# A change to a kernel

A Trainium2 kernel in raw Bass. Each change is traced through the code before it is run; then its result is given, and at the end why.

## The inputs

The reference program's inputs, by name, type and shape:

~~~text
x: float32 [16, 112, 256]
ctx_1024: float32 [16, 375, 256]
mask_BxSxS2_ik0: int32 [16, 112, 375]
L0_attn_w_qkv: float32 [256, 768]
L0_attn_w_out: float32 [256, 256]
L0_attn_pos_bias: float32 [44, 16]
L0_attn_scale_embed: float32 [44, 16]
L0_attn_if_gain: float32 [16]
L0_xattn_wq: float32 [256, 1024]
L0_xattn_wk: float32 [256, 1024]
L0_xattn_wv: float32 [256, 1024]
L0_xattn_wo: float32 [1024, 256]
L0_xattn_bo: float32 [256]
L0_xattn_w1: float32 [256, 1024]
L0_xattn_b1: float32 [1024]
L0_xattn_w2: float32 [1024, 256]
L0_xattn_b2: float32 [256]
L0_xattn_ln1_g: float32 [256]
L0_xattn_ln1_b: float32 [256]
L0_xattn_ln2_g: float32 [256]
L0_xattn_ln2_b: float32 [256]
L0_ffn_W_up: float32 [64, 1024]
L0_ffn_A_up: float32 [64, 64, 32]
L0_ffn_B_up: float32 [64, 64, 32]
L0_ffn_scale_up: float32 [1]
L0_ffn_bias_up: float32 [4096]
L0_ffn_W_down: float32 [64, 4096]
L0_ffn_A_down: float32 [64, 32, 64]
L0_ffn_B_down: float32 [64, 32, 64]
L0_ffn_scale_down: float32 [1]
L0_ffn_bias_down: float32 [1024]
L1_attn_A: float32 [128, 128]
L1_attn_B_w: float32 [128, 256]
L1_attn_B_b: float32 [128]
L1_attn_C_w: float32 [256, 128]
L1_attn_C_b: float32 [256]
L1_attn_D_w: float32 [256, 256]
L1_attn_D_b: float32 [256]
L1_attn_s_w1: float32 [128, 256]
L1_attn_s_b1: float32 [128]
L1_attn_s_w2: float32 [128, 128]
L1_attn_s_b2: float32 [128]
L1_attn_g_w: float32 [256, 256]
L1_attn_g_b: float32 [256]
L1_xattn_Wq: float32 [256, 256]
L1_xattn_Wk: float32 [256, 256]
L1_xattn_Wv: float32 [256, 256]
L1_ffn_Wg: float32 [16, 256]
L1_ffn_We_gate: float32 [16, 128, 256]
L1_ffn_We_up: float32 [16, 128, 256]
L1_ffn_We_down: float32 [16, 256, 128]
L1_ffn_Ws_gate: float32 [512, 256]
L1_ffn_Ws_up: float32 [512, 256]
L1_ffn_Ws_down: float32 [256, 512]
L1_ffn_Wsg: float32 [1, 256]
L2_attn_Wl: float32 [256, 256]
L2_attn_Wr: float32 [256, 256]
L2_attn_att_l: float32 [1, 32]
L2_attn_att_r: float32 [1, 32]
L2_attn_Wf: float32 [256, 256]
L2_attn_ln_gamma: float32 [256]
L2_attn_ln_beta: float32 [256]
L2_xattn_Wq: float32 [256, 256]
L2_xattn_bq: float32 [256]
L2_xattn_Wk: float32 [256, 256]
L2_xattn_bk: float32 [256]
L2_xattn_Wv: float32 [256, 256]
L2_xattn_bv: float32 [256]
L2_xattn_qn_scale: float32 [256]
L2_xattn_qn_bias: float32 [256]
L2_xattn_kn_scale: float32 [256]
L2_xattn_kn_bias: float32 [256]
L2_xattn_vn_scale: float32 [256]
L2_xattn_vn_bias: float32 [256]
L2_xattn_Wo: float32 [256, 256]
L2_xattn_bo: float32 [256]
L2_ffn_router_w: float32 [8, 256]
L2_ffn_router_b: float32 [8]
L2_ffn_w1: float32 [8, 2048, 256]
L2_ffn_b1: float32 [8, 2048]
L2_ffn_w2: float32 [8, 256, 1024]
L2_ffn_b2: float32 [8, 256]
L3_attn_ln1_g: float32 [256]
L3_attn_ln1_b: float32 [256]
L3_attn_ln2_g: float32 [256]
L3_attn_ln2_b: float32 [256]
L3_attn_ca_sub_w: float32 [2, 768, 256]
L3_attn_ca_Wl_w: float32 [1, 2]
L3_attn_ca_W_w: float32 [768, 256]
L3_attn_ca_B_w: float32 [768, 256]
L3_attn_ca_sub_b: float32 [2, 768]
L3_attn_ca_Wl_b: float32 [1, 2]
L3_attn_ca_W_b: float32 [768]
L3_attn_ca_B_b: float32 [768]
L3_attn_cp_sub_w: float32 [2, 256, 256]
L3_attn_cp_Wl_w: float32 [1, 2]
L3_attn_cp_W_w: float32 [256, 256]
L3_attn_cp_B_w: float32 [256, 256]
L3_attn_cp_sub_b: float32 [2, 256]
L3_attn_cp_Wl_b: float32 [1, 2]
L3_attn_cp_W_b: float32 [256]
L3_attn_cp_B_b: float32 [256]
L3_attn_cf_sub_w: float32 [2, 1024, 256]
L3_attn_cf_Wl_w: float32 [1, 2]
L3_attn_cf_W_w: float32 [1024, 256]
L3_attn_cf_B_w: float32 [1024, 256]
L3_attn_cf_sub_b: float32 [2, 1024]
L3_attn_cf_Wl_b: float32 [1, 2]
L3_attn_cf_W_b: float32 [1024]
L3_attn_cf_B_b: float32 [1024]
L3_attn_cm_sub_w: float32 [2, 256, 1024]
L3_attn_cm_Wl_w: float32 [1, 2]
L3_attn_cm_W_w: float32 [256, 1024]
L3_attn_cm_B_w: float32 [256, 1024]
L3_attn_cm_sub_b: float32 [2, 256]
L3_attn_cm_Wl_b: float32 [1, 2]
L3_attn_cm_W_b: float32 [256]
L3_attn_cm_B_b: float32 [256]
L3_xattn_Wq: float32 [256, 256]
L3_xattn_bq: float32 [256]
L3_xattn_Wk: float32 [256, 256]
L3_xattn_bk: float32 [256]
L3_xattn_Wv: float32 [256, 256]
L3_xattn_bv: float32 [256]
L3_xattn_Wo: float32 [256, 256]
L3_xattn_bo: float32 [256]
L3_ffn_W_fc: float32 [1024, 256]
L3_ffn_ln_w: float32 [1024]
L3_ffn_ln_b: float32 [1024]
L3_ffn_W_proj: float32 [256, 1024]
~~~

## The kernel

This version passes the check below. Parts that the changes do not touch are left out, as marked.

~~~python
from contextlib import ExitStack
import concourse.bass as bass
from concourse import mybir
from concourse.alu_op_type import AluOpType as ALU
F32 = mybir.dt.float32
I32 = mybir.dt.int32
U32 = mybir.dt.uint32
ACT = mybir.ActivationFunctionType
AX = mybir.AxisListType
NB, T, D = 16, 112, 256
S = 375
ST, SP_ = 3, 125
U = 4
NCH = NB // U
N4 = U * T
KD = D // 128
# ... lines 17 to 19 left out
        self.sem = core.semaphore(name)
        self.offset, self.per = {}, 0
# ... lines 22 to 26 left out
    def step(self, step, u=0):
        at, count = self.offset[step]
        assert u < count and self.raised % self.per == at + u, (step, u, self.raised)
        self.raised += 1
        return self.sem
    def at(self, c, step, u=0):
        at, count = self.offset[step]
        assert u < count
        return c * self.per + (at + u + 1)
# ... lines 36 to 53 left out
        self.ps = stack.enter_context(nc.psum_tensor("ps", [128, 8, 512], F32))
# ... lines 55 to 70 left out
        self.t, self.at, self.loads = core.arena[i], 0, []
# ... lines 72 to 96 left out
def norm_vector(core, dve, norm, first=U, stop=NB):
# ... lines 98 to 110 left out
def norm_pool(core, norm, first=U, stop=NB):
# ... lines 112 to 117 left out
def twice_vector(core, dve, norm, twice, first=U, stop=NB):
# ... lines 119 to 124 left out
def twice_pool(core, twice, first=U, stop=NB):
# ... lines 126 to 144 left out
    def __init__(self, core, run, name, rows_=T, eps=EPS, parts=1, units=U):
        self.core, self.rows, self.eps, self.parts, self.units = core, rows_, eps, parts, units
# ... lines 147 to 173 left out
class L0Banded:
# ... lines 175 to 177 left out
    HK = H // KD
# ... lines 179 to 198 left out
    def build(self, core, run):
        nc, ps, H, HD, HK, J, NEAR, PAD, GD, NG = core.nc, core.ps, self.H, self.HD, self.HK, self.J, self.NEAR, self.PAD, self.GD, self.NG
# ... lines 201 to 314 left out
        def _(dve):
# ... lines 316 to 347 left out
            def biased(c, g):
# ... lines 349 to 354 left out
                dve.wait_ge(pe_g.sem, pe_g.at(c, "turned", g))
# ... lines 356 to 359 left out
                    dve.wait_ge(ve_g.sem, ve_g.at(c, "biased", NG - 1))
# ... lines 361 to 425 left out
            def turned(c):
                for b in range(KD):
                    act.wait_ge(pe_x.sem, pe_x.at(c, "xT", b))
                    nc.scalar.copy(xT[:, b], ps[:, 6 + b, 0:N4]).then_inc(ac_x.step("xT", b), 1)
# ... lines 430 to 483 left out
        def _(ten):
# ... lines 485 to 510 left out
            def back(c, g):
# ... lines 512 to 514 left out
                    ten.wait_ge(ve_g.sem, ve_g.at(c, "biased", g - 2))
                elif c:
                    ten.wait_ge(ve_g.sem, ve_g.at(c - 1, "biased", NG - 2 + g))
# ... lines 518 to 601 left out
    I = H * E
# ... lines 603 to 615 left out
        nc, d, ps, H, E, I, W = core.nc, core.dram, core.ps, self.H, self.E, self.I, self.W
# ... lines 617 to 643 left out
        bank = lambda i: 2 * ((i + 2) % 4)
# ... lines 645 to 896 left out
        self.sem = core.semaphore(name)
        self.count = {n: k + 1 for k, n in enumerate(numbers)}
        self.raised = 0
    def step(self, n):
        self.raised += 1
        assert self.count[n] == self.raised, (n, self.raised)
        return self.sem
    def at(self, n):
        return self.count[n]
class L0Kron:
    name = "L0_ffn"
    E, K = 64, 2
    R = NB * T // 4
    G = R // 2
    I, F = 32, 64
# ... lines 912 to 922 left out
        n, E, I, F = self.name + "_", self.E, self.I, self.F
# ... lines 924 to 936 left out
    def build(self, core, run):
        nc, d, ps, sb = core.nc, core.dram, core.ps, run.sbuf
        G, E, K, I, F, P, R, CG, C, CHUNKS, RING = self.G, self.E, self.K, self.I, self.F, self.P, self.R, self.CG, self.C, self.CHUNKS, self.RING
# ... lines 940 to 965 left out
        pe_t, ve_t = Turns(core, "tensor_turn", range(count)), Turns(core, "vector_turn", range(count))
# ... lines 967 to 973 left out
        def _(sp):
            run.prefetch(sp)
            sp.wait_ge(ve.sem, ve.at(NCH - 1, "kept", U - 1))
# ... lines 977 to 982 left out
            def store(q, s):
                dst = y_rows.rearrange("(g d r) (o n) -> r d o g n", d=2, r=2, n=I)
                pairs = slice(s * CG // 4, (s + 1) * CG // 4)
                sp.wait_ge(ve_t.sem, ve_t.at(first[f"z{q}"] + 2 * s + 1))
# ... lines 987 to 1008 left out
        def _(dve):
            def normalise(c):
                for u in range(U):
                    normed(core, xn[:, u], U * c + u).then_inc(ve.step("xn", u), 1)
                for u in range(U):
                    normed(core, core.y[0:T, U * c + u, :], U * c + u).then_inc(ve.step("kept", u), 1)
# ... lines 1015 to 1032 left out
                nc.vector.tensor_copy(at[:, :, :].rearrange("p k n -> p n k"), which[:, :, 0:K]).then_inc(ve_r.step("at"), 1)
# ... lines 1034 to 1048 left out
            def turned(name, i):
                n = first[name]
                dve.wait_ge(pe_t.sem, pe_t.at(n))
                nc.vector.tensor_copy(hots[i % 2][:, 0, :], ps[:, even(n), 0:4 * CG]).then_inc(ve_t.step(n), 1)
            def gathered_up(name, t):
                n = first[name] + t
                dve.wait_ge(pe_t.sem, pe_t.at(n))
                nc.vector.tensor_copy(table[:, :, 4 * t:4 * t + 4].rearrange("p g s -> p s g"),
                                      ps[:, even(n), 0:4 * CG].rearrange("p (s g) -> p s g", s=4)).then_inc(ve_t.step(n), 1)
            def gathered_dn(name, t):
                n = first[name] + t
                dve.wait_ge(pe_t.sem, pe_t.at(n))
                nc.vector.tensor_copy(table.rearrange("p g (k s) -> p k s g", k=K)[:, :, 2 * t:2 * t + 2, :],
                                      ps[:, even(n), 0:4 * CG].rearrange("p (k s g) -> p k s g", k=K, s=2)).then_inc(ve_t.step(n), 1)
            def inner(name, q):
                for t in range(INNER):
                    n, g = first[name] + t, q * CG + 16 * t
                    dve.wait_ge(pe_t.sem, pe_t.at(n))
                    nc.vector.tensor_copy(flat[:, g * F:(g + 8) * F], ps[:, even(n), :]).then_inc(ve_t.step(n), 1)
            def outward(name, q):
                for t in range(INNER):
                    n, g = first[name] + t, q * CG + 16 * t
                    dve.wait_ge(pe_t.sem, pe_t.at(n))
                    nc.vector.scalar_tensor_tensor(out=h[:, g:g + 16, :], in0=ps[:, even(n):even(n) + 2, :].rearrange("p b (g f) -> p (b g) f", f=F), scalar=self.scale_up,
                                                   in1=self.bias_up.unsqueeze(1).to_broadcast([128, 16, F]), op0=ALU.mult, op1=ALU.add).then_inc(ve_t.step(n), 1)
            def sums(name):
                n = first[name]
                dve.wait_ge(pe_t.sem, pe_t.at(n))
                nc.vector.tensor_copy(lgT[:, 0, :], ps[:, even(n), 0:CG]).then_inc(ve_t.step(n), 1)
            def logits(name):
                n = first[name]
                dve.wait_ge(pe_t.sem, pe_t.at(n))
                nc.vector.tensor_copy(lgd[:, :, :].rearrange("p c e -> p (c e)"), ps[0:P, even(n), 0:C * E]).then_inc(ve_t.step(n), 1)
                dve.wait_ge(ve_t.sem, ve_t.at(n))
            def ended(name, q):
                for t in range(LAST):
# ... lines 1085 to 1093 left out
                    ins.then_inc(ve_t.step(n), 1)
# ... lines 1095 to 1151 left out
        def _(act):
# ... lines 1153 to 1162 left out
            def turned(name, i):
                n = first[name]
                act.wait_ge(pe_t.sem, pe_t.at(n))
                nc.scalar.copy(hots[i % 2][:, 1, :], ps[:, even(n) + 1, 0:4 * CG]).then_inc(ac_t.step(n), 1)
# ... lines 1167 to 1181 left out
            def gelu(name, q):
                for t in range(INNER):
                    n, g = first[name] + t, q * CG + 16 * t
                    act.wait_ge(ve_t.sem, ve_t.at(n))
# ... lines 1186 to 1225 left out
        def _(ten):
# ... lines 1227 to 1241 left out
            def banks_free(n):
                if n >= RING:
                    ten.wait_ge(ve_t.sem, ve_t.at(n - RING))
                    if n - RING in by_scalar:
                        ten.wait_ge(ac_t.sem, ac_t.at(n - RING))
            def turned(name, i):
                n = first[name]
                banks_free(n)
                ten.wait_ge(ve_r.sem, ve_r.at(i, "weighted"))
                for w in range(2):
                    for k in range(K):
                        for c in range(C):
                            r = c % 2
                            at = (r * K + k) * CG + c // 2 * P
                            for half in range(2):
                                ins = nc.tensor.matmul(ps[half * E:(half + 1) * E, even(n) + w, at:at + P], spread[:, w, k * C + c, :], core.ident[0:P, 0:P], start=True, stop=True)
                ins.then_inc(pe_t.step(n), 1)
            def gather_up(name, i, w):
                for t in range(GATHER):
                    n = first[name] + t
                    banks_free(n)
                    if t == 0:
                        ten.wait_ge(ve_t.sem, ve_t.at(first[f"t_up{i}"]))
# ... lines 1265 to 1273 left out
            def gather_dn(name, i, w):
                for t in range(GATHER):
                    n = first[name] + t
                    banks_free(n)
                    if t == 0:
                        ten.wait_ge(ve_t.sem, ve_t.at(first[f"t_dn{i}"]))
# ... lines 1280 to 1289 left out
            def table_kept(name):
                n = first[name] + GATHER - 1
                ten.wait_ge(ve_t.sem, ve_t.at(n))
# ... lines 1293 to 1329 left out
            def logits(name, of):
                n = first[name]
                banks_free(n)
                ten.wait_ge(ve_t.sem, ve_t.at(first[of]))
# ... lines 1334 to 1390 left out
class Mlp:
    H = 1024
    HK = H // 128
    def build(self, core, run):
        nc, ps, HK = core.nc, core.ps, self.HK
# ... lines 1396 to 1399 left out
        pe_t, pe_u, pe_o = Progress(core, "tensor_yT", ("yT", KD)), Progress(core, "tensor_up", ("up", HK)), Progress(core, "tensor_out", "out")
# ... lines 1401 to 1520 left out
class L1State:
# ... lines 1522 to 1541 left out
    def build(self, core, run):
        nc, ps, DIST = core.nc, core.ps, self.DIST
# ... lines 1544 to 1548 left out
        squared, squares = core.semaphore("squared"), core.semaphore("squares")
# ... lines 1550 to 1681 left out
class L1Cross:
# ... lines 1683 to 1688 left out
    def build(self, core, run):
        nc, d, ps, sb = core.nc, core.dram, core.ps, run.sbuf
# ... lines 1691 to 1694 left out
        kept, e = sb("kept", [T, 2, S]), sb("e", [T, 3, S])
# ... lines 1696 to 1699 left out
        per = lambda eng, n: Progress(core, eng + "_" + n, (n, 1))
        pe_x, pe_q, pe_e, pe_p, pe_a, pe_o = (per("tensor", n) for n in ("xT", "qT", "e", "pT", "ac", "out"))
        ac_x, ac_q, ac_e, ac_p, ac_a = (per("scalar", n) for n in ("xT", "qT", "exp", "pT", "acT"))
        ve_x, ve_k, ve_m, ve_r, ve_o, ve_s = (per("vector", n) for n in ("xn", "kept", "masked", "rden", "out", "stats"))
# ... lines 1704 to 1740 left out
        def _(dve):
# ... lines 1742 to 1747 left out
            def masked(n):
                dve.wait_ge(pe_e.sem, pe_e.at(n, "e"))
                dve.wait_ge(po_k.sem, po_k.at(n, "keep"))
                nc.vector.tensor_tensor(kept[:, n % 2], ps[0:T, n % 2, 0:S], keep[:, n % 2], ALU.mult).then_inc(ve_k.step("kept"), 1)
# ... lines 1752 to 1754 left out
                dve.wait_ge(ve_k.sem, ve_k.at(n, "kept"))
                nc.vector.tensor_tensor_reduce(e[:, n % 3], kept[:, n % 2], low[:, n % 2], -1.0, 3e38, ALU.add, ALU.min,
# ... lines 1757 to 1791 left out
            def turned(n):
                if n >= 2:
                    act.wait_ge(pe_q.sem, pe_q.at(n - 2, "qT"))
                act.wait_ge(pe_x.sem, pe_x.at(n, "xT"))
                nc.scalar.copy(xT[:, n % 2], ps[:, XT, 0:KD * T]).then_inc(ac_x.step("xT"), 1)
# ... lines 1797 to 1830 left out
        def _(ten):
# ... lines 1832 to 1845 left out
            def scores(n):
                ten.wait_ge(ac_q.sem, ac_q.at(n, "qT"))
                ten.wait_ge(ctxT_in[n % RK], (n // RK + 1) * DMA)
                if n >= 2:
                    ten.wait_ge(ve_k.sem, ve_k.at(n - 2, "kept"))
# ... lines 1851 to 1902 left out
class Experts:
    K = 2
    TS = 128
# ... lines 1906 to 1920 left out
    def build(self, core, run):
        self.next_begin(core, run)
        nc, d, ps, E, K, TS, HM, NT, R = core.nc, core.dram, core.ps, self.E, self.K, self.TS, self.HM, self.NT, self.R
        WU, WD, XR, HR, YR, LAG = self.WU, self.WD, self.XR, self.HR, self.YR, self.LAG
        sb, block = run.sbuf, run.block
        rows_in = core.scratch("rows_in", [NB * T, D])
        rows_out = core.scratch("rows_out", [K * NB * T + NT * TS, D])
# ... lines 1928 to 1930 left out
        at, number = sb("at", [T, K, NB]), sb("number", [T, K, NB])
        hot, goes = sb("hot", [T, K, E, NB]), sb("goes", [T, E, NB])
        chain, upto, earlier = sb("chain", [T, E, NB]), sb("upto", [T, E, NB]), sb("earlier", [T, E, NB])
        rank, first, place, tmp = sb("rank", [T, E]), sb("first", [T, E]), sb("place", [T, E, NB]), sb("tmp", [T, K, E, NB])
        slot, slot_i, tile_i, spot_i = sb("slot", [T, K, NB]), *(sb(n, [T, K, NB], I32) for n in ("slot_i", "tile_i", "spot_i"))
        wide_spots, tiles_of = sb("spots", [128, K, NB, TS]), sb("tiles_of", [T, K, NB, NT])
        spots = wide_spots[0:T]
        fresh, again, nowhere = (sb(n, [128, NT]) for n in ("fresh", "again", "nowhere"))
        source, dest = sb("source", [128, NT], U32), sb("dest", [128, NT], U32)
        s, e2, rden = sb("s", [T, K, NB]), sb("e2", [T, NB]), sb("rden", [T, NB])
        J = -(-NB * T // TS)
        more, tiles, tiles_w, ended = sb("more", [E, J]), sb("tiles", [E, 1]), sb("tiles_w", [E, 128]), sb("ended", [E, NT])
        table_f, table = sb("table_f", [1, NT]), sb("table", [1, NT], I32)
        XO = XR - self.XS
        xs, xsT = sb("xs", [128, XO, D]), sb("xsT", [128, 2, KD, TS])
        more_xs = wide_spots[:, :, :, :].rearrange("p k n s -> p (k n s)").rearrange("p (n d) -> p n d", d=D)
        xs_at = lambda i: xs[:, i % XR, :] if i % XR < XO else more_xs[:, i % XR - XO, :]
        silu, hT, ys = sb("silu", [128, 2, TS]), sb("hT", [128, HR, HM, TS]), sb("ys", [128, YR, D])
# ... lines 1949 to 1954 left out
        per = lambda eng, n, c=1: Progress(core, eng + "_" + n, (n, c))
# ... lines 1956 to 1958 left out
        ve_p = Progress(core, "vector_place", ("at", 1), ("hot", K), ("goes", 1), ("upto", 1), ("earlier", 1), ("gap", 1), ("more", 1), ("tiles", 1), ("wide", 1),
                        ("rank", 1), ("ended", 1), ("first", 1), ("place", 1), ("tmp", K), ("slot", K), ("slot_i", 1), ("tile_i", 1), ("spot_i", 1))
        ve_o = Progress(core, "vector_spots", ("tiles", 1), ("numbers", 1), ("spots", 1))
        ve_b = Progress(core, "vector_table", ("table_f", 1), ("table", 1))
        ve_i = Progress(core, "vector_index", ("fresh", 1), ("again", 1), ("source", 1), ("nowhere", 1), ("dest", 1))
        ve_s = Progress(core, "vector_share", ("den", 1), ("s1", 1), ("s2", 1))
# ... lines 1965 to 1971 stand in the diff
            def up_weights(i):
                e = sp.value_load(table[0:1, i:i + 1], min_val=0, max_val=E - 1)
                sp.dma_start(self.up_at(i % WU), d[self.name + "_up"][bass.ds(e, 1)].rearrange("a p n -> p (a n)")).then_inc(fed_u[i % WU], DMA)
            def down_weights(i):
                e = sp.value_load(table[0:1, i:i + 1], min_val=0, max_val=E - 1)
# ... lines 1977 to 1988 left out
            for i in range(NT):
                if self.joined:
                    if i + WU < NT:
                        sp.wait_ge(made.sem, made.at(i, "ys"))
                        up_weights(i + WU)
                    continue
                if i + WU < NT:
                    sp.wait_ge(ve_h.sem, ve_h.at(i, "h", HM - 1))
                    up_weights(i + WU)
                if i >= LAG and i - LAG + WD < NT:
                    sp.wait_ge(made.sem, made.at(i - LAG, "ys"))
                    down_weights(i - LAG + WD)
            for w in range(YR):
                sp.wait_ge(stored[w], DMA * len(range(w, NT, YR)))
# ... lines 2003 to 2007 left out
        def _(pool):
            def gather(i):
                if i >= XR:
                    pool.wait_ge(pe_t.sem, pe_t.at(i - XR, "xsT"))
                nc.gpsimd.indirect_dma_start(out=xs_at(i), out_offset=None, in_=rows_in[:, :],
                                             in_offset=bass.IndirectOffsetOnAxis(ap=source[:, i:i + 1], axis=0)).then_inc(gathered[i % XR], DMA)
            def scatter(i):
                pool.wait_ge(made.sem, made.at(i, "ys"))
                nc.gpsimd.indirect_dma_start(out=rows_out[:, :], out_offset=bass.IndirectOffsetOnAxis(ap=dest[:, i:i + 1], axis=0),
                                             in_=ys[:, i % YR, :], in_offset=None).then_inc(stored[i % YR], DMA)
# ... lines 2018 to 2020 left out
            nc.gpsimd.memset(chain[:, :, 0:1], 0.0).then_inc(marked, 1)
            pool.wait_ge(run.arrived, run.loads)
            for k in range(K):
                nc.gpsimd.tensor_scalar(number[:, k], self.token, float(k * NB * T + 1), None, ALU.add).then_inc(po_n.step("number", k), 1)
            self.next_pool(core, run, pool)
# ... lines 2026 to 2031 stand in the diff
                if i + XR - 1 < NT:
                    gather(i + XR - 1)
                if i >= LAG:
                    scatter(i - LAG)
            for i in range(NT - LAG, NT):
# ... lines 2037 to 2040 left out
        def _(dve):
# ... lines 2042 to 2054 left out
            nc.vector.tensor_copy(at[:, :, :].rearrange("p k n -> p n k"), which[:, :, 0:K]).then_inc(ve_p.step("at"), 1)
            dve.wait_ge(run.arrived, run.loads)
            dve.wait_ge(ve_p.sem, ve_p.at(0, "at"))
# ... lines 2058 to 2067 left out
            nc.vector.tensor_tensor(earlier[:, :, :], upto[:, :, :], goes[:, :, :], ALU.subtract).then_inc(ve_p.step("earlier"), 1)
# ... lines 2069 to 2077 left out
            nc.vector.tensor_scalar(ended[:, :], self.iota[0:E, 0:NT], ps[0:E, 5, 0:1], None, ALU.is_ge).then_inc(ve_p.step("ended"), 1)
            dve.wait_ge(ve_p.sem, ve_p.at(0, "rank"))
            nc.vector.scalar_tensor_tensor(out=first[:, :], in0=ps[0:T, 6, 0:E], scalar=float(TS), in1=rank[:, :], op0=ALU.mult, op1=ALU.add).then_inc(ve_p.step("first"), 1)
# ... lines 2081 to 2092 left out
            nc.vector.tensor_scalar(spot_i[:, :, :], slot_i[:, :, :], TS - 1, None, ALU.bitwise_and).then_inc(ve_p.step("spot_i"), 1)
            dve.wait_ge(po_n.sem, po_n.at(0, "number", K - 1))
            dve.wait_ge(ve_p.sem, ve_p.at(0, "spot_i"))
            for k in range(K):
                nc.vector.tensor_tensor(tiles_of[:, k], self.iota[0:T, 0:NT].unsqueeze(1).to_broadcast([T, NB, NT]),
                                        tile_i[:, k, :].unsqueeze(2).to_broadcast([T, NB, NT]), ALU.is_equal).then_inc(ve_o.step("tiles"), 1)
                dve.wait_ge(ve_o.sem, ve_o.at(k, "tiles"))
                nc.vector.tensor_tensor(tiles_of[:, k], tiles_of[:, k], number[:, k, :].unsqueeze(2).to_broadcast([T, NB, NT]), ALU.mult).then_inc(ve_o.step("numbers"), 1)
                nc.vector.tensor_tensor(spots[:, k], self.iota[0:T, :].unsqueeze(1).to_broadcast([T, NB, TS]),
                                        spot_i[:, k, :].unsqueeze(2).to_broadcast([T, NB, TS]), ALU.is_equal).then_inc(ve_o.step("spots"), 1)
                if k == 0:
                    dve.wait_ge(pe_p.sem, pe_p.at(0, "table"))
                    nc.vector.tensor_scalar(table_f[:, :], ps[0:1, 4, 0:NT], float(E - 1), None, ALU.min).then_inc(ve_b.step("table_f"), 1)
# ... lines 2106 to 2108 left out
            index = ps[:, 7, 0:NT]
# ... lines 2110 to 2122 left out
            nc.vector.tensor_tensor(s[:, 1, :], s[:, 0, :], e2[:, :], ALU.mult).then_inc(ve_s.step("s2"), 1)
            if self.shared:
                for c in range(NCH - 1):
                    self.shared_products(core, dve, c)
                    self.shared_sums(core, dve, c)
# ... lines 2128 to 2134 stand in the diff
                    dve.wait_ge(pe_d.sem, pe_d.at(i - HR, "down"))
                dve.wait_ge(ac_s.sem, ac_s.at(i, "silu", m))
                value, h = ps[:, 2 + b % 4, TS:2 * TS], hT[:, i % HR, m]
                if self.biased:
                    ins = nc.vector.scalar_tensor_tensor(out=h, in0=value, scalar=self.bias(i % WU, HM + m), in1=silu[:, b % 2], op0=ALU.add, op1=ALU.mult)
                else:
                    ins = nc.vector.tensor_tensor(h, value, silu[:, b % 2], ALU.mult)
                ins.then_inc(ve_h.step("h", m), 1)
            def result(i):
                if i >= YR:
                    dve.wait_ge(stored[i % YR], DMA * (i // YR))
# ... lines 2146 to 2154 stand in the diff
                if self.biased and i >= LAG:
                    result(i - LAG)
                self.next_vector_tile(core, run, dve, i)
            if self.biased:
                for i in range(NT - LAG, NT):
                    result(i)
            if self.shared:
                self.shared_products(core, dve, NCH - 1)
            dve.wait_ge(ve_s.sem, ve_s.at(0, "s2"))
            for g in range(NCH):
                if self.shared and g == NCH - 1:
                    self.shared_sums(core, dve, g)
                    dve.wait_ge(self.ve_sh.sem, self.ve_sh.at(g, "add", U - 1))
# ... lines 2168 to 2184 left out
        def _(act):
# ... lines 2186 to 2189 left out
            def logits(c):
                act.wait_ge(pe_l.sem, pe_l.at(c, "lgT"))
                src = ps[0:R, 4 + c % 2, 0:N4]
                if self.biased:
# ... lines 2194 to 2209 left out
            if self.shared:
# ... lines 2211 to 2214 left out
            def hidden(i, m):
                b = i * HM + m
                if b >= 2:
                    act.wait_ge(ve_h.sem, ve_h.at((b - 2) // HM, "h", (b - 2) % HM))
                act.wait_ge(pe_u.sem, pe_u.at(i, "up", m))
                src = ps[:, 2 + b % 4, 0:TS]
                if self.biased:
                    ins = nc.scalar.activation(silu[:, b % 2], src, ACT.Silu, bias=self.bias(i % WU, m))
                else:
                    ins = nc.scalar.activation(silu[:, b % 2], src, ACT.Silu)
                ins.then_inc(ac_s.step("silu", m), 1)
            def result(i):
                if i >= YR:
# ... lines 2228 to 2234 stand in the diff
                    result(i - LAG)
            if not self.biased:
                for i in range(NT - LAG, NT):
                    result(i)
            if self.shared:
                self.shared_bend(core, act, NCH - 1)
        @block.tensor
        def _(ten):
# ... lines 2243 to 2280 left out
            nc.tensor.matmul(ps[0:1, 4, 0:NT], core.ones[0:E, 0:1], ended[:, :], start=True, stop=True).then_inc(pe_p.step("table"), 1)
            if self.shared:
                for m in range(2):
                    self.shared_up(core, ten, 0, m)
            for k in range(K):
                ten.wait_ge(ve_o.sem, ve_o.at(k, "spots"))
                for n in range(NB):
                    ins = nc.tensor.matmul(ps[:, 7, 0:NT], spots[:, k, n, :], tiles_of[:, k, n, :], start=(k == 0 and n == 0), stop=(k == K - 1 and n == NB - 1))
            ins.then_inc(pe_i.step("index"), 1)
            if self.shared:
                for m in range(2, self.SM):
                    self.shared_up(core, ten, 0, m)
                ten.wait_ge(ve_i.sem, ve_i.at(0, "dest"))
                self.shared_down(core, ten, 0)
                for c in range(1, NCH - 1):
                    for m in range(self.SM):
                        self.shared_up(core, ten, c, m)
# ... lines 2298 to 2310 stand in the diff
                    if b >= 4:
                        ten.wait_ge(ve_h.sem, ve_h.at((b - 4) // HM, "h", (b - 4) % HM))
                    for half in range(2):
                        for k in range(KD):
                            ins = nc.tensor.matmul(ps[:, 2 + b % 4, half * TS:(half + 1) * TS], self.up(i % WU, k, half * HM + m), xsT[:, i % 2, k],
                                                   start=(k == 0), stop=(k == KD - 1))
                    ins.then_inc(pe_u.step("up", m), 1)
            def result(i):
                if i >= 2:
                    ten.wait_ge(made.sem, made.at(i - 2, "ys"))
# ... lines 2321 to 2324 left out
                for m in range(HM):
                    ten.wait_ge(ve_h.sem, ve_h.at(i, "h", m))
                    ins = nc.tensor.matmul(ps[:, 6 + i % 2, 0:D], hT[:, i % HR, m], self.down(i % WD, m), start=(m == 0), stop=(m == HM - 1))
# ... lines 2328 to 2330 left out
            for i in range(NT):
                if i + 1 < NT:
# ... lines 2333 to 2336 left out
            for i in range(NT - LAG, NT):
                result(i)
            if self.shared:
                for m in range(self.SM):
                    self.shared_up(core, ten, NCH - 1, m)
                ten.wait_ge(made.sem, made.at(NT - 1, "ys"))
# ... lines 2343 to 2345 left out
class L1Experts(Experts):
    name = "L1_ffn"
    E, HM = 16, 1
    R = E + 1
    NT = tiles_for_any(E, Experts.TS)
    WU, WD, XR, XS, HR, YR, LAG = 8, 8, 22, 16, 4, 8, 2
    shared, biased, joined = True, False, True
    UP, DOWN = KD * 2 * 128, D
    SM = 512 // 128
    def weights(self, a, d):
# ... lines 2356 to 2362 left out
        self.token, self.nowhere = a.load(d["token"], T, NB), a.load(d[n + "nowhere"], 128, self.NT)
        self.before = a.load(d["before"], 128, 128)
        self.upto = a.load(d["upto"][0:self.E, 0:self.E], self.E, self.E)
        self.steps = a.load(every(d["expert_steps"], self.E), self.E, -(-NB * T // self.TS))
# ... lines 2367 to 2380 left out
    def build(self, core, run):
# ... lines 2382 to 2384 left out
        self.pe_s = Progress(core, "tensor_shared", ("up", SM), "down")
        self.ac_g = Progress(core, "scalar_gate", ("gate", 1))
        self.ac_sh, self.ve_sh = Progress(core, "scalar_shared", ("silu", SM)), Progress(core, "vector_shared", ("h", SM), "add")
        super().build(core, run)
    def shared_products(self, core, dve, c):
        nc, ps = core.nc, core.ps
        for m in range(self.SM):
            dve.wait_ge(self.ac_sh.sem, self.ac_sh.at(c, "silu", m))
            nc.vector.tensor_tensor(self.sh[:, m], ps[:, 2 + m % 2, 0:N4], self.ssilu[:, m % 2], ALU.mult).then_inc(self.ve_sh.step("h", m), 1)
    def shared_sums(self, core, dve, c):
        nc, ps = core.nc, core.ps
        dve.wait_ge(self.ac_g.sem, self.ac_g.at(0, "gate"))
        for u in range(U):
            dve.wait_ge(self.pe_s.sem, self.pe_s.at(c, "down", u))
            n = U * c + u
            x = core.x[0:T, n, :]
            nc.vector.scalar_tensor_tensor(out=x, in0=ps[0:T, 4 + u, 0:D], scalar=self.gate[:, n:n + 1], in1=x,
                                           op0=ALU.mult, op1=ALU.add).then_inc(self.ve_sh.step("add", u), 1)
    def shared_gate(self, core, act, lg):
        core.nc.scalar.activation(self.gate[:, :], lg[:, :, self.E], ACT.Sigmoid).then_inc(self.ac_g.step("gate"), 1)
    def shared_bend(self, core, act, c):
        for m in range(self.SM):
            if c and m < 2:
                act.wait_ge(self.ve_sh.sem, self.ve_sh.at(c - 1, "h", self.SM - 2 + m))
            elif m >= 2:
                act.wait_ge(self.ve_sh.sem, self.ve_sh.at(c, "h", m - 2))
            act.wait_ge(self.pe_s.sem, self.pe_s.at(c, "up", m))
            core.nc.scalar.activation(self.ssilu[:, m % 2], core.ps[:, m % 2, 0:N4], ACT.Silu).then_inc(self.ac_sh.step("silu", m), 1)
    def shared_up(self, core, ten, c, m):
        nc, ps = core.nc, core.ps
        if m >= 2:
            ten.wait_ge(self.ve_sh.sem, self.ve_sh.at(c, "h", m - 2))
# ... lines 2417 to 2420 left out
        ins.then_inc(self.pe_s.step("up", m), 1)
    def shared_down(self, core, ten, c):
        nc, ps, SM = core.nc, core.ps, self.SM
        for u in range(U):
            for m in range(SM):
                if u == 0:
                    ten.wait_ge(self.ve_sh.sem, self.ve_sh.at(c, "h", m))
                ins = nc.tensor.matmul(ps[0:T, 4 + u, 0:D], self.sh[:, m, u * T:(u + 1) * T], self.sd[:, m, :], start=(m == 0), stop=(m == SM - 1))
            ins.then_inc(self.pe_s.step("down", u), 1)
class L2Experts(Experts):
    name = "L2_ffn"
    E, HM = 8, 1024 // 128
    R = E
    NT = tiles_for_any(E, Experts.TS)
    WU, WD, XR, XS, HR, YR, LAG = 2, 2, 4, 0, 2, 4, 1
    shared, biased, joined = False, True, False
    UP, DOWN = KD * 2 * 1024, HM * D
    def weights(self, a, d):
        n = self.name + "_"
        self.ups, self.downs = a.take(128, self.WU, self.UP + 2 * self.HM), a.take(128, self.WD, self.DOWN + D)
# ... lines 2441 to 2443 left out
        self.token, self.nowhere = a.load(d["token"], T, NB), a.load(d[n + "nowhere"], 128, self.NT)
        self.before = a.load(d["before"], 128, 128)
        self.upto = a.load(d["upto"][0:self.E, 0:self.E], self.E, self.E)
        self.steps = a.load(every(d["expert_steps"], self.E), self.E, -(-NB * T // self.TS))
# ... lines 2448 to 2471 left out
        self.made = Ahead(core, run.following.items)
# ... lines 2473 to 2489 left out
        n, k, made, following = self.made.n, i - 2, self.made, run.following
# ... lines 2491 to 2507 left out
class L2Graph:
# ... lines 2509 to 2520 left out
    def build(self, core, run):
        nc, ps, H, HD, NH, PAIRS, HALVES = core.nc, core.ps, self.H, self.HD, self.NH, self.PAIRS, self.HALVES
# ... lines 2523 to 2533 left out
        per = lambda eng, n, c=1: Progress(core, eng + "_" + n, (n, c))
        pe_x, pe_f, pe_m, pe_s, pe_d = per("tensor", "xT"), per("tensor", "f"), per("tensor", "maxT"), per("tensor", "spread"), per("tensor", "den")
# ... lines 2536 to 2539 left out
        ve_t = Progress(core, "vector_top", ("top", 1), ("diag", 1))
# ... lines 2541 to 2565 left out
        def _(dve):
# ... lines 2567 to 2583 left out
            def highest(f):
                dve.wait_ge(pe_m.sem, pe_m.at(f, "maxT"))
                nc.vector.tensor_reduce(top[:, f:f + 1], ps[0:NH * H, P2, 0:T], AX.X, ALU.max).then_inc(ve_t.step("top"), 1)
                dve.wait_ge(ve_t.sem, ve_t.at(f, "top"))
                nc.vector.tensor_scalar(diag[:, f], core.ident[0:NH * H, 0:NH * H], top[:, f:f + 1], None, ALU.mult).then_inc(ve_t.step("diag"), 1)
            def exponents(f):
                m, left = ps[0:T, P2, 128:128 + NH * H], half(0, f)
                dve.wait_ge(pe_s.sem, pe_s.at(f, "spread"))
# ... lines 2592 to 2681 left out
            def turned(n):
                act.wait_ge(pe_x.sem, pe_x.at(n, "xT"))
                nc.scalar.copy(xT[:, n], ps[:, XT, 0:KD * T]).then_inc(ac_x.step("xT"), 1)
# ... lines 2685 to 2712 left out
        def _(ten):
# ... lines 2714 to 2735 left out
            def spread(f):
                ten.wait_ge(ve_t.sem, ve_t.at(f, "diag"))
                nc.tensor.matmul(ps[0:T, P2, 128:128 + NH * H], core.ones[0:NH * H, 0:T], diag[:, f], start=True, stop=True).then_inc(pe_s.step("spread"), 1)
# ... lines 2739 to 2790 left out
class L2Cross:
# ... lines 2792 to 2814 left out
    def build(self, core, run):
        nc, d, ps, H, HD, Z, NQ, HQ, W, STEPS, RAW, TP = core.nc, core.dram, core.ps, self.H, self.HD, self.Z, self.NQ, self.HQ, self.W, self.STEPS, self.RAW, self.TP
# ... lines 2817 to 2836 left out
        per = lambda eng, n, c=1: Progress(core, eng + "_" + n, (n, c))
        pe_x, pe_a, pe_q, pe_k, pe_kT = per("tensor", "xT"), per("tensor", "qp"), per("tensor", "qT"), per("tensor", "kv", ST), per("tensor", "kT", NQ)
        pe_s, pe_m, pe_t, pe_p = per("tensor", "scores"), per("tensor", "maxT"), per("tensor", "turned"), per("tensor", "pv")
# ... lines 2840 to 2849 left out
        po_d, ve_t, po_e = per("pool", "drop"), per("vector", "keep"), per("pool", "kept", 2)
# ... lines 2851 to 2855 left out
        def _(sp):
            for n in range(NB):
# ... lines 2858 to 2865 left out
                if n >= 2:
                    sp.wait_ge(ve_t.sem, ve_t.at(n - 2, "keep"))
                sp.dma_start(maskT[:, n % 2].rearrange("p (s t) -> p s t", s=ST), d["maskT"][n].rearrange("(s p) t -> p s t", p=SP_)).then_inc(hidden[n % 2], DMA)
        @block.gpsimd
        def _(pool):
            def biased(n, s):
# ... lines 2872 to 2895 left out
            def only_kept(i):
                n = i // NQ
                if i % NQ == 0:
                    pool.wait_ge(ve_t.sem, ve_t.at(n, "keep"))
                for half in range(2):
                    pool.wait_ge(ac_e.sem, ac_e.at(i, "exp", half))
                    p = pT[:, i % 2, 2 * half * ST:(2 * half + 2) * ST, :].bitcast(I32).rearrange("p (h s) t -> p h (s t)", h=2)
                    nc.gpsimd.tensor_tensor(p, p, keep[:, n % 2].unsqueeze(1).to_broadcast([SP_, 2, ST * TP]), ALU.mult).then_inc(po_e.step("kept", half), 1)
# ... lines 2904 to 2937 left out
        def _(dve):
# ... lines 2939 to 2976 left out
            def lowest(i, g):
# ... lines 2978 to 2980 left out
                dve.wait_ge(pe_s.sem, pe_s.at(i, "scores"))
# ... lines 2982 to 2984 left out
            def kept(n):
                dve.wait_ge(hidden[n % 2], (n // 2 + 1) * 2 * DMA)
                if n >= 2:
                    dve.wait_ge(po_e.sem, po_e.at(NQ * (n - 2) + NQ - 1, "kept", 1))
                nc.vector.tensor_scalar(keep[:, n % 2].rearrange("p (s t) -> p s t", s=ST)[:, :, 0:T], maskT[:, n % 2].rearrange("p (s t) -> p s t", s=ST),
                                        0.0, None, ALU.not_equal).then_inc(ve_t.step("keep"), 1)
# ... lines 2991 to 3117 left out
            def turned(n, bank):
                act.wait_ge(pe_x.sem, pe_x.at(n, "xT"))
                nc.scalar.copy(xT[:, n % 2], ps[:, bank, 0:KD * T]).then_inc(ac_x.step("xT"), 1)
# ... lines 3121 to 3131 left out
                act.wait_ge(pe_t.sem, pe_t.at(i, "turned"))
# ... lines 3133 to 3193 left out
        def _(ten):
# ... lines 3195 to 3221 left out
            def scores(i, g):
# ... lines 3223 to 3232 left out
                ins.then_inc(pe_s.step("scores"), 1)
# ... lines 3234 to 3245 left out
            def attend(i, bank):
                n, j = i // NQ, i % NQ
                ten.wait_ge(po_e.sem, po_e.at(i, "kept", 1))
# ... lines 3249 to 3374 left out
class L3Cross:
# ... lines 3376 to 3393 left out
    def build(self, core, run):
        nc, d, ps, H, HD, Z, NQ, HQ, W, STEPS = core.nc, core.dram, core.ps, self.H, self.HD, self.Z, self.NQ, self.HQ, self.W, self.STEPS
# ... lines 3396 to 3407 left out
        both, high, low_h = sb("both", [128, 2]), sb("high", [128, 2]), sb("low_h", [128, 2])
# ... lines 3409 to 3413 left out
        per = lambda eng, n, c=1: Progress(core, eng + "_" + n, (n, c))
        pe_x, pe_q, pe_k, pe_v = per("tensor", "xT"), per("tensor", "q"), per("tensor", "k", KD), per("tensor", "v", 2)
        pe_s, pe_m, pe_t, pe_p = per("tensor", "scores"), per("tensor", "maxT"), per("tensor", "turned"), per("tensor", "pv")
# ... lines 3417 to 3440 left out
                    sp.wait_ge(pe_t.sem, pe_t.at(NQ * (n - 2) + NQ - 1, "turned"))
# ... lines 3442 to 3505 left out
        def _(dve):
# ... lines 3507 to 3521 left out
            def lowest(i, g):
                dve.wait_ge(pe_s.sem, pe_s.at(i, "scores"))
# ... lines 3524 to 3606 left out
            def turned(n, bank):
                act.wait_ge(pe_x.sem, pe_x.at(n, "xT"))
                if n >= 2:
                    act.wait_ge(pe_q.sem, pe_q.at(n - 2, "q"))
                nc.scalar.copy(xT[:, n % 2], ps[:, bank, 0:KD * T]).then_inc(ac_x.step("xT"), 1)
# ... lines 3612 to 3626 left out
                act.wait_ge(pe_t.sem, pe_t.at(i, "turned"))
# ... lines 3628 to 3669 left out
        def _(ten):
# ... lines 3671 to 3692 left out
            def scores(i, g):
# ... lines 3694 to 3702 left out
                ins.then_inc(pe_s.step("scores"), 1)
# ... lines 3704 to 3819 left out
        self.core, self.items, self.n = core, items, len(items)
# ... lines 3821 to 3827 left out
        self.core.nc.vector.scalar_tensor_tensor(out=i.s0, in0=i.s1, scalar=i.mix[:, 1:2], in1=i.s0, op0=ALU.mult, op1=ALU.add).then_inc(self.mixed, 1)
# ... lines 3829 to 3844 left out
    turned = "T" if w else ""
# ... lines 3846 to 3848 left out
class L3Self:
# ... lines 3850 to 3876 left out
    def build(self, core, run):
        nc, ps, H, HD, Z, NQ, HQ, W = core.nc, core.ps, self.H, self.HD, self.Z, self.NQ, self.HQ, self.W
# ... lines 3879 to 3890 left out
        made = Ahead(core, following.items)
        per = lambda eng, n, c=1: Progress(core, eng + "_" + n, (n, c))
        pe_x, pe_q, pe_k, pe_v, pe_b = per("tensor", "xT"), per("tensor", "q"), per("tensor", "k"), per("tensor", "v"), per("tensor", "bias")
        pe_s, pe_t, pe_p = per("tensor", "scores"), per("tensor", "turned", 2), per("tensor", "pv")
# ... lines 3895 to 3897 left out
        ac_x, ac_k, ac_v, ac_s = per("scalar", "xT"), per("scalar", "k"), per("scalar", "v"), per("scalar", "scores", 2)
# ... lines 3899 to 3933 left out
        def _(dve):
# ... lines 3935 to 3940 left out
            def kept(n):
# ... lines 3942 to 4039 left out
            def turned(n):
                for b in range(KD):
                    act.wait_ge(pe_x.sem, pe_x.at(n, "xT"))
                    ins = nc.scalar.activation(xT[:, n % 2, b * T:(b + 1) * T], ps[:, 7 if n == 1 else 6, b * T:(b + 1) * T], ACT.Identity,
                                               bias=self.shift[:, b:b + 1], scale=self.gain[:, b:b + 1])
                ins.then_inc(ac_x.step("xT"), 1)
# ... lines 4046 to 4057 left out
                    act.wait_ge(pe_t.sem, pe_t.at(n - 2, "turned", 1))
# ... lines 4059 to 4065 left out
                    act.wait_ge(pe_t.sem, pe_t.at(n, "turned", f))
# ... lines 4067 to 4125 left out
            def turned(n, f):
                ten.wait_ge(ve_s.sem, ve_s.at(n, "sub", f))
                for g in range(2):
                    for j in range(NQ):
                        at = j * T
                        ins = nc.tensor.transpose(ps[0:T, 4 + 2 * f + g, at:at + T], half(p, n, f)[:, g * HT + at:g * HT + at + T], core.ident[0:T, 0:T])
                ins.then_inc(pe_t.step("turned", f), 1)
# ... lines 4133 to 4256 left out
class L3Feed:
    name = "L3_ffn"
    H = 1024
    HK = H // 128
# ... lines 4261 to 4267 left out
    def build(self, core, run):
        nc, ps, H, HK = core.nc, core.ps, self.H, self.HK
# ... lines 4270 to 4273 left out
        norm, written, made, column = (core.semaphore(t) for t in ("norm", "written", "made", "column"))
        sums, lines, spread = core.semaphore("sums"), core.semaphore("lines"), core.semaphore("spread")
        pe_t, pe_u = Progress(core, "tensor_xT", ("xT", KD)), Progress(core, "tensor_up", ("up", HK))
        pe_s, pe_o = Progress(core, "tensor_squares", ("squares", 1)), Progress(core, "tensor_out", "out")
        ac_t, ac_g, ac_s = Progress(core, "scalar_xT", ("xT", KD)), Progress(core, "scalar_gelu", ("gelu", HK)), Progress(core, "scalar_square", ("square", HK))
# ... lines 4279 to 4445 left out
        self.core, self.stack, self.block, self.ahead, self.following = core, stack, block, ahead, following
# ... lines 4447 to 4455 left out
        sem, arena = self.ahead
# ... lines 4457 to 4468 left out
        core = Core(nc, d, stack)
        core.out = out.rearrange("b t c -> t b c")
# ... lines 4471 to 4477 left out
        core.stage = "begin"
        x_in, x_stats = [core.semaphore(f"x_in{c}") for c in range(NCH)], core.semaphore("x_stats")
        first = core.semaphore("ident")
        core.x_in, lead = x_in, core.semaphore("lead")
# ... lines 4482 to 4508 left out
        before, used = ExitStack(), []
# ... lines 4510 to 4524 left out
        core.stack = stack
        core.stage = "end"
# ... lines 4527 to 4557 left out
        both = np.stack([a.pop(f"L0_ffn_{m}_{k}") for m in "AB"], axis=1)
# ... lines 4559 to 4597 left out
def kernel(**inputs):
# ... lines 4599 to 4602 left out
    dram = {k: nc.dram_tensor("in_" + k, v.shape, mybir.dt.from_np(v.dtype), kind="ExternalInput").ap()
# ... lines 4604 to 4608 left out
~~~

## The check

Each version is built for the chip and then run in the instruction-level simulator with its race detector on. The run must end, and the outputs must be finite and agree with the reference within bounds. A version can fail by a data race, a semaphore race, a deadlock, NaN or inf, wrong values, a read of memory that it has not written, or a refusal by the build. The simulator fills memory that was never written with NaN and refuses most reads of bytes that still belong to an earlier tile.

## Change 1, to the kernel above

~~~diff
--- before.py
+++ after.py
@@ -1965,7 +1965,7 @@
         pe_p = Progress(core, "tensor_place", ("rank", 1), ("count", 1), ("base", 1), ("end", 1), ("table", 1))
         pe_i = per("tensor", "index")
         pe_t, pe_u, pe_d = per("tensor", "xsT"), per("tensor", "up", HM), per("tensor", "down")
-        ve_t, ve_h, ac_s, made = per("vector", "xsT"), per("vector", "h", HM), per("scalar", "silu", HM), per("made", "ys")
+        kept_t, ve_h, ac_s, made = per("kept", "xsT"), per("vector", "h", HM), per("scalar", "silu", HM), per("made", "ys")
         ve_e = Progress(core, "vector_end", ("first", U), ("second", U), ("stats", U))
         @block.sync
         def _(sp):
@@ -2026,6 +2026,8 @@
             pool.wait_ge(written, DMA * NCH)
             pool.wait_ge(ve_i.sem, ve_i.at(0, "source"))
             for i in range(XR - 1):
+                if self.shared:
+                    pool.wait_ge(self.pe_s.sem, i + 2)
                 gather(i)
             pool.wait_ge(ve_i.sem, ve_i.at(0, "dest"))
             for i in range(NT):
@@ -2128,7 +2130,7 @@
                 dve.wait_ge(self.ve_sh.sem, self.ve_sh.at(NCH - 2, "add", U - 1))
             def turned(i):
                 dve.wait_ge(pe_t.sem, pe_t.at(i, "xsT"))
-                nc.vector.tensor_copy(xsT[:, i % 2].rearrange("p k s -> p (k s)"), ps[:, i % 2, 0:KD * TS]).then_inc(ve_t.step("xsT"), 1)
+                nc.vector.tensor_copy(xsT[:, i % 2].rearrange("p k s -> p (k s)"), ps[:, i % 2, 0:KD * TS]).then_inc(kept_t.step("xsT"), 1)
             def hidden(i, m):
                 b = i * HM + m
                 if m == 0 and i >= HR:
@@ -2146,9 +2148,10 @@
                 dve.wait_ge(pe_d.sem, pe_d.at(i, "down"))
                 nc.vector.tensor_tensor(ys[:, i % YR], ps[:, 6 + i % 2, 0:D], self.bias_down(i % WD), ALU.add).then_inc(made.step("ys"), 1)
             self.next_vector(core, run, dve)
-            turned(0)
+            if self.biased:
+                turned(0)
             for i in range(NT):
-                if i + 1 < NT:
+                if self.biased and i + 1 < NT:
                     turned(i + 1)
                 for m in range(HM):
                     hidden(i, m)
@@ -2228,7 +2231,14 @@
                     act.wait_ge(stored[i % YR], DMA * (i // YR))
                 act.wait_ge(pe_d.sem, pe_d.at(i, "down"))
                 nc.scalar.copy(ys[:, i % YR], ps[:, 6 + i % 2, 0:D]).then_inc(made.step("ys"), 1)
+            def turned(i):
+                act.wait_ge(pe_t.sem, pe_t.at(i, "xsT"))
+                nc.scalar.copy(xsT[:, i % 2].rearrange("p k s -> p (k s)"), ps[:, i % 2, 0:KD * TS]).then_inc(kept_t.step("xsT"), 1)
+            if not self.biased:
+                turned(0)
             for i in range(NT):
+                if not self.biased and i + 1 < NT:
+                    turned(i + 1)
                 for m in range(HM):
                     hidden(i, m)
                 if not self.biased and i >= LAG:
@@ -2298,13 +2308,15 @@
                     self.shared_down(core, ten, c)
             def turn(i):
                 if i >= 2:
-                    ten.wait_ge(ve_t.sem, ve_t.at(i - 2, "xsT"))
+                    ten.wait_ge(kept_t.sem, kept_t.at(i - 2, "xsT"))
                 ten.wait_ge(gathered[i % XR], DMA * (i // XR + 1))
                 for k in range(KD):
                     ins = nc.tensor.transpose(ps[:, i % 2, k * TS:(k + 1) * TS], xs_at(i)[:, k * 128:(k + 1) * 128], core.ident[:, :])
                 ins.then_inc(pe_t.step("xsT"), 1)
             def hidden(i):
-                ten.wait_ge(ve_t.sem, ve_t.at(i, "xsT"))
+                ten.wait_ge(kept_t.sem, kept_t.at(i, "xsT"))
+                if self.shared and i == 2:
+                    ten.wait_ge(self.ve_sh.sem, self.ve_sh.at(NCH - 2, "add", U - 1))
                 ten.wait_ge(fed_u[i % WU], DMA * (i // WU + 1))
                 for m in range(HM):
                     b = i * HM + m
~~~

### Trace

1. The diff, hunk by hunk.
   - Hunk 1: `ve_t` becomes `kept_t = per("kept", "xsT")`, one count per tile, semaphore name `kept_xsT`.
   - Hunk 2: with `self.shared`, Pool waits for `self.pe_s.sem` to reach `i + 2` before each of the first XR - 1 gathers.
   - Hunk 3: the vector `turned` raises `kept_t`. It writes `xsT[:, i % 2]` from PSUM bank i % 2.
   - Hunk 4: the vector calls of `turned` run only when `self.biased`.
   - Hunk 5: ScalarE gains a `turned`, called when not `self.biased`.
   - Hunk 6: the tensor `turn` and `hidden` wait on `kept_t`, and `hidden(2)` also waits for `ve_sh` at (NCH - 2, "add", U - 1) when shared.

2. Names. `L1Experts` has `shared, biased, joined = True, False, True`; `L2Experts` has `False, True, False`. In L1 only ScalarE raises `kept_t`; in L2 only VectorE does. Does each kernel half have exactly one raiser? `if self.biased: turned(0)` and `if not self.biased: turned(0)` exclude each other, and the loop calls carry the same tests. `made` already has this split. Calls run 0, then 1 to NT - 1, so the `step` assertion holds. No printed line of `Experts` still uses `ve_t`; the omitted lines cannot be checked.

3. Pool waits. Can `pe_s` reach 22? `Progress(core, "tensor_shared", ("up", SM), "down")` has SM = 4 ups, and `shared_down` raises `down` for u = 0 to 3, so 8 per chunk. Chunks 0, 1 and 2 before the tile loop give 24.
   - i = 0 waits for 2, the second up of chunk 0.
   - i = 10 waits for 12, the last up of chunk 1.
   - i = 20 waits for 22, the second down of chunk 2.
   
   `self.pe_s` is set before `super().build`, and L2 never evaluates it. Only TensorE raises this semaphore, so no foreign increment can meet the wait.

4. Does the rise of `pe_s` need a gather? `shared_up` waits on `ve_sh`; `shared_down` on `ve_sh`, with chunk 0 preceded by `ve_i` "dest". `shared_bend` waits on `pe_s` and `ve_sh`; `shared_products` on `ac_sh`; `shared_sums` on `ac_g` and `pe_s`. None of these waits on `gathered`. TensorE first needs one in `turn(0)`, after its 24 increments, so Pool's waits are met by then. A later start for gathers cannot expose `wide_spots` either: the kept wait for "source" remains ahead of the first gather. No cycle here.

5. ScalarE `turned`: `nc.scalar.copy(xsT[:, i % 2]..., ps[:, i % 2, 0:KD * TS])` moves [128, 256] float32 from PSUM to SBUF. The Trainium skill's PSUM page lets ScalarE read PSUM, and the shape matches the vector copy.

6. Banks 0 and 1. Can `turn(0)` overwrite what `shared_bend(2)` still reads? The last reads are m = 2 (bank 0) and m = 3 (bank 1). `shared_down(2)` waits for `ve_sh` "h" m = 0 to 3, and each h waits for `ac_sh` "silu" m, so both reads are complete. `turn(2)` on bank 0 waits for `kept_t` at 0, `turn(3)` for 1, `turn(NT - 1)` for NT - 3.
   
   After the loop, `shared_up(NCH - 1, 0)` reuses bank 0 with no wait for m < 2. `hidden(NT - 1)` waited for the last `kept_t`, so all ScalarE reads of banks 0 and 1 are finished.

7. `xsT` slot reuse. ScalarE's `turned(2)` overwrites slot 0, read by the tensor `hidden(0)`. It waits for `pe_t` at 2. The printed start of the tensor loop has `if i + 1 < NT:`; its body is left out. The `kept_t` conditions fit `turn(i + 1)` before `hidden(i)`, placing `turn(2)` after `hidden(0)`. The TensorE page says matmuls complete in program order, so `pe_t` at 2 covers those reads. The moved copy retained this wait. In the other direction `hidden(i)` waits for `kept_t` at i.

8. The move frees TensorE from VectorE's earlier wait for chunk 2's sums. What can now start too soon? HM = 1, so `hidden(i)` writes bank 2 + i % 4.
   - `hidden(0)`, bank 2, and `hidden(1)`, bank 3: `shared_products(2)` reads these, finished by the `shared_down(2)` waits in step 6.
   - `hidden(2)`, bank 4: `shared_sums(2)` with u = 0 reads it. The new wait for "add" U - 1 comes first. Its value is 2·8 + 4 + 4 = 24, if `ve_sh` counts 4 h and 4 adds per chunk.
   - `hidden(3)`, bank 5: later than that wait.
   - `result(0)`, bank 6, and `result(1)`, bank 7: each waits for `ve_h`, raised by VectorE after its own printed wait for (NCH - 2, "add", U - 1).
   
   Is waiting only for the last add enough for all four? They run on VectorE in queue order, and one in-order queue raises the count to 24 only with every add finished. The bank suspicion closes.

9. New overlap on other memory: ScalarE's `hidden(0)` and `hidden(1)` write `silu`, whereas shared work uses `ssilu`. VectorE's sums write `core.x` and read banks 4 to 7. ScalarE then reads banks 0 to 3. No common bank.

10. Waits removed from VectorE with its `turned`: `pe_t` at i. Its `hidden(i)` keeps `ac_s` at i and, from i = 4, `pe_d` at i - HR. The value comes through `pe_u`, then `ac_s`. `shared_products(NCH - 1)` rewrites `self.sh` after `shared_sums(2)` waited for the downs. Nothing used the lost wait.

11. Does the loop lock up? On ScalarE, trip i is `turned(i + 1)`, `hidden(i)`, `result(i - 2)`.
   - Trip 0: `turned(0)` needs `turn(0)`, free once gather 0 lands; `turned(1)` needs `turn(1)`, which needs no `kept_t`.
   - Trip 2: `turned(3)` needs `turn(3)`, which needs `kept_t` at 1, given in trip 0. ScalarE `hidden(2)` needs `ve_h` 0 and `pe_u` 2; the latter needs VectorE's sums, which need only shared work. `result(0)` needs `pe_d` 0, after `ve_h` 0.
   - Trip 10: `result(8)` needs `stored[0]` at 16, from `scatter(0)` on Pool trip 2. Before that Pool issues `gather(23)`, needing `pe_t` at 1.
   - Last: no `turned`; the tail results need `pe_d` of NT - 2 and NT - 1, whose h values precede them.
   
   Every wait points to an earlier trip or an engine already ahead.

12. The riskiest new access is the tensor `hidden(2)` write to bank 4 against VectorE's chunk 2 sum; `ten.wait_ge(self.ve_sh.sem, self.ve_sh.at(NCH - 2, "add", U - 1))` orders it. Banks 2 and 3 are closed by the `shared_down` waits, banks 6 and 7 by `ve_h`. Values are unchanged by the move. Residual doubt lies in omitted lines, chiefly the tensor loop body and the scalar lines before `hidden`. The forecast is a pass.

Verdict before the run: it passes the check (chance of passing: 87 in 100).

### Result

The version passed the check. It also gave the right result on a Trainium2 chip.

## Why change 1 passed

A near version failed with a data race:

~~~text
PsumBankConflict: PSUM bank conflict (core 0): PE WRITE(ps) and the earlier DVE READ(ps) both use PSUM bank 4, partitions 0-31, and nothing orders them: the earlier instruction is DVE instruction #1765 and engine PE is only synchronized with DVE instructions through #1764.
[cut]
~~~

From that version to this one:

~~~diff
--- before.py
+++ after.py
@@ -2316,4 +2316,6 @@
             def hidden(i):
                 ten.wait_ge(kept_t.sem, kept_t.at(i, "xsT"))
+                if self.shared and i == 2:
+                    ten.wait_ge(self.ve_sh.sem, self.ve_sh.at(NCH - 2, "add", U - 1))
                 ten.wait_ge(fed_u[i % WU], DMA * (i // WU + 1))
                 for m in range(HM):
~~~

In L1 the copy of `xsT` moved from VectorE to ScalarE. The copy on VectorE stood after the chunk 2 sums in its queue, so TensorE's wait on `ve_t` also ordered those sums. The new `kept_t` is raised by ScalarE and says nothing about them. The place most easily broken is PSUM bank 4: with HM = 1, `hidden(2)` writes `ps[:, 2 + b % 4, ...]`, bank 4, while `shared_sums` reads `ps[0:T, 4 + u, 0:D]` at u = 0.

The line that keeps it right is `ten.wait_ge(self.ve_sh.sem, self.ve_sh.at(NCH - 2, "add", U - 1))`, value 2·8 + 4 + 4 = 24, the last add of chunk 2.

The near version lacks exactly those two lines, and its run reports a PE write and an earlier DVE read of bank 4, ordered only through #1764. Likely #1764 is the last product (TensorE waits for that "h" in `shared_down`) and #1765 the u = 0 add. The bank rule comes from the message and the Trainium skill's PSUM page: two engines on one bank and quadrant must be ordered.

Bank 5 comes later in TensorE's order; banks 6 and 7 wait on `ve_h`, raised after VectorE's own wait for that add.

The trace in hindsight. The forecast was right. Step 8 decided it: it placed `hidden(2)` on bank 4, found the chunk 2 sum reading that bank, and closed the pair with the new wait, value 24, which the near version's message bears out. Recounted, 24 increments of `pe_s`, a top Pool wait of 22, and `gather(23)` waiting on tile 1 all hold.



Step 7 rested on the left-out body of the tensor loop, and step 11 used its order and a `DMA` of 16 that is not printed. The passing run settles, in the simulator, the doubts about the unseen lines, the Pool waits and a lock-up. The chip run gave the right result.

To carry over. When a copy moves to another engine and its semaphore with it, list what the old engine's queue placed before that copy, and check that each PSUM bank read there is still ordered before the waiting engine's next write to it.
